# A change to a kernel

A Trainium2 kernel in raw Bass. Each change is traced through the code before it is run; then its result is given, and at the end why.

## The inputs

From the reference program:

~~~python
kernel_name = 'mk_decoder_postln_d1_seqx_r4_98a34b'
~~~

The reference program's inputs, by name, type and shape:

~~~text
x: float32 [4, 512, 256]
ctx_1024: float32 [4, 512, 256]
L0_attn_w_in: float32 [128, 256]
L0_attn_w_out: float32 [256, 128]
L0_attn_w_gate: float32 [256, 256]
L0_attn_b_gate: float32 [256]
L0_attn_log_decay: float32 [64]
L0_attn_frequency: float32 [64]
L0_attn_coupling: float32 [4, 16, 16]
L0_attn_w_mlp1: float32 [1024, 256]
L0_attn_b_mlp1: float32 [1024]
L0_attn_w_mlp2: float32 [256, 1024]
L0_attn_b_mlp2: float32 [256]
L0_attn_ln1_g: float32 [256]
L0_attn_ln1_b: float32 [256]
L0_attn_ln2_g: float32 [256]
L0_attn_ln2_b: float32 [256]
L0_xattn_wq_w: float32 [256, 256]
L0_xattn_wq_b: float32 [256]
L0_xattn_wk_w: float32 [256, 256]
L0_xattn_wk_b: float32 [256]
L0_xattn_wv_w: float32 [256, 256]
L0_xattn_wv_b: float32 [256]
L0_xattn_wo_w: float32 [256, 256]
L0_xattn_wo_b: float32 [256]
L0_ffn_Wr: float32 [48, 256]
L0_ffn_W1: float32 [48, 4, 256, 256]
L0_ffn_b1: float32 [48, 4, 256]
L0_ffn_W2: float32 [48, 4, 256, 64]
L0_ffn_b2: float32 [48, 4, 64]
~~~

## The kernel

This version passes the check below. Parts that the changes do not touch are left out, as marked.

~~~python
from contextlib import ExitStack
import numpy as np
import concourse.bass as bass
from concourse import mybir
F32 = mybir.dt.float32
BF16 = mybir.dt.bfloat16
U32 = mybir.dt.uint32
I32 = mybir.dt.int32
ALU = mybir.AluOpType
ACT = mybir.ActivationFunctionType
AX = mybir.AxisListType
P = 128
B, T, D = 4, 512, 256
TT = T // P
# ... lines 15 to 19 left out
MLP = 1024
MT = MLP // P
NH, HD = 16, 16
GH = 4
NG = NH // GH
# ... lines 25 to 32 left out
E, S = 48, 4
# ... lines 34 to 49 left out
LAST_IN_BANK = [max(n + 1 for n in range(NG * NSH) if n % 3 == u) for u in range(3)]
SHARED_Q = SHARED[::-1]
TILES_OF = [(0, 1), (2,), (3,), ()]
CUTS = [(3, 3), (4, 4), (3, 3), (0, 0)]
MID = 2
def _cut(tiles, cuts):
    banks = [(i, n, heads) for i in tiles
             for n, heads in enumerate(SHARED_Q[i], sum(len(q) for q in SHARED_Q[:i]))]
    return banks[:cuts[0]], banks[cuts[0]:cuts[1]], banks[cuts[1]:]
SCORED = [_cut(tiles, cuts) for tiles, cuts in zip(TILES_OF, CUTS)]
TASKS = {
    (0, 0): ([("query_in", 0, 1), ("query_in", 1, 1)], [], [], []),
    (0, 2): ([], [("bias", 0, 0)], [], []),
    (0, 3): ([], [("query", 0, 1)], [("query", 1, 1)], [("heads", 1, -1)]),
# ... lines 64 to 67 left out
    (2, 1): ([], [("norm", 0, -1)], [], [("heads", 0, 0)]),
# ... lines 69 to 72 left out
IN_TIME = sorted((g + NG * -ahead, j, n, m, name, k, ahead) for (g, j), lists in TASKS.items()
# ... lines 74 to 82 left out
class Signal:
    def __init__(self, sem, per, unit=1):
        self.s, self.per, self.unit = sem, per, unit
    def now(self, b, k):
        return (b * self.per + (self.per + k)) * self.unit
    def before(self, b, k):
        return (b * self.per + k) * self.unit
def build(nc, x, ctx_in, w_in, w_gate, w_out, coupling, w_mlp1, w_mlp2, w_q, w_kv, w_o, w_r,
# ... lines 91 to 96 left out
    with stack:
        def sb(name, shape, dt=F32):
            return stack.enter_context(nc.sbuf_tensor(name, shape, dt))
        def sem(name):
            return stack.enter_context(nc.semaphore(name))
        def signal(name, per, unit=1):
            return Signal(sem(name), per, unit)
        PS = stack.enter_context(nc.psum_tensor("PS", [P, 8 * 512], F32))
        def bank(n, k=1):
            return PS[:, n * 512:(n + k) * 512]
        X = sb("X", [P, B * TT, D])
        Y = sb("Y", [P, B * TT, D])
        A = sb("arena", [P, ARENA])
        ring_a = sb("ring_a", [P, 3, W1C + W2C])
        ident = sb("ident", [P, P])
        identb = sb("identb", [P, P], BF16)
        cos_t = sb("cos_t", [P, C])
        sin_t = sb("sin_t", [P, C])
        sin_u = sb("sin_u", [P, C])
        vec = sb("vec", [P, VCOLS])
        row = sb("row", [P, 6 * D])
        wq_s = sb("wq_s", [P, KT, D])
        wkv_s = sb("wkv_s", [P, KT, 2 * D])
        wo_s = sb("wo_s", [P, KT, D])
        wr_s = sb("wr_s", [P, KT, 64])
        stats = sb("stats", [P, TT, 6])
        mv = sb("mv", [P, TT, 2])
        ve = sb("ve", [P, TT])
        rstd = sb("rstd", [P, TT])
        mhalf = sb("mhalf", [P, TT])
        causal = sb("causal", [P, P], BF16)
        Mx = sb("Mx", [P, 2, TT, GH])
        Mr = sb("Mr", [P, TT, GH])
        nst = sb("nst", [P, 2, TT, GH, NPC], BF16)
# ... lines 131 to 136 stand in the diff
            used[0] += n
            assert used[0] <= ARENA, used
            return A[:, a:a + n]
        wm1_s = carve(KT * MLP).rearrange("p (k n) -> p k n", k=KT)
        wm2_s = carve(MT * D).rearrange("p (k n) -> p k n", k=MT)
        xT2 = carve(KT * T).rearrange("p (k n) -> p k n", k=KT)
        xn = carve(TT * D).rearrange("p (t n) -> p t n", t=TT)
        wi_s = carve(KT * P).rearrange("p (k n) -> p k n", k=KT)
        wg_s = carve(KT * D).rearrange("p (k n) -> p k n", k=KT)
        wc_s = carve(D)
        wout_s = carve(D)
        hid = carve(MT * T).rearrange("p (k n) -> p k n", k=MT)
        mlp_end = used[0]
        cb_s = carve(P)
        decay = carve(T)
        rot = carve(T)
        rot2 = carve(T)
        ysc = carve(T)
        yc = carve(T)
        ys = carve(T)
        xT1 = carve(KT * T).rearrange("p (k n) -> p k n", k=KT)
        gz = carve(TT * D).rearrange("p (t n) -> p t n", t=TT)
        hg = carve(TT * D).rearrange("p (t n) -> p t n", t=TT)
        ph_i = carve(C).bitcast(I32)
# ... lines 161 to 273 left out
        m1 = signal("m1", MT)
        silu = signal("silu", MT)
        m2 = signal("m2", 1)
        ln3 = signal("ln3", 1 + 3 * TT)
        rs3 = signal("rs3", 2)
# ... lines 279 to 291 left out
        kq_in = [signal(f"kq_in{g}", NRD, 16) for g in range(NG)]
        ones = sem("ones")
# ... lines 294 to 296 left out
        smm = signal("smm", NG * NSH)
        mxs = signal("mxs", NG * NSH)
        mneg = signal("mneg", NG * 4)
        ntp = signal("ntp", NG)
        nte = signal("nte", NG * 2)
        stm = signal("stm", NG * NSH)
        exq = signal("exq", NG * NSH)
        msk = signal("msk", NG * TT)
        pvs = signal("pvs", NG * TT)
        oev = signal("oev", NG)
        otp = signal("otp", NG)
        odv = signal("odv", NG * 2)
# ... lines 309 to 382 left out
        spare_banks = [5, 7]
        score_banks, exp_banks = (0, 1, 2), (3, 4)
        def spare(k):
            return bank(spare_banks[k % 2])
        def slots(b, do, first=False, last=False):
            for g in range(NG):
                prev = (b, g - 1) if g > 0 else None if first else (b - 1, NG - 1)
                then = (b, g + 1) if g + 1 < NG else None if last else (b + 1, 0)
# ... lines 391 to 403 left out
        def _(sp):
# ... lines 405 to 411 left out
            sp.dma_start(wm2_s, w_mlp2.rearrange("(k p) n -> p k n", p=P)).then_inc(w_mlp, 16)
# ... lines 413 to 456 left out
            def query_out(b):
                sp.wait_ge(qsd.s, qsd.now(b, KT + 1))
                sp.dma_start(pieces_v[1], qp).then_inc(q_out.s, 16)
            def pieces_in(b, g, n, dst, runs, landed):
                heads = slice(GH * g, GH * g + GH)
                at = GH * (g % 2)
                if g == 0:
                    sp.wait_ge(landed.s, landed.now(b, 1))
                for r, c in enumerate(runs):
                    part = pieces[n, c, g // 2].rearrange("(d h) t -> d h t", d=HD)[:, at:at + GH, :]\
                        .rearrange("d h t -> d (h t)")
                    sp.dma_start(dst[HD * r:HD * r + HD, heads, :].rearrange("p h t -> p (h t)"),
                                 part).then_inc(kq_in[g].s, 16)
            def keys_in(b, g):
                sp.wait_ge(stm.s, stm.before(b, (g + 1) * NSH))
                pieces_in(b, g, 0, KTs, K_PIECES, k_out)
            def queries_in(b, g):
                sp.wait_ge(stm.s, stm.before(b, (g + 1) * NSH))
                pieces_in(b, g, 1, QTs, Q_PIECES, q_out)
            def outputs(b):
                sp.wait_ge(ln4.s, ln4.now(b, 2 + 3 * TT))
                sp.dma_start(x2_v[b], x2b).then_inc(x2o.s, 16)
                sp.dma_start(sums_v[0, b], x2b).then_inc(x2o.s, 16)
            sp.wait_ge(ln2.s, ln2.now(B - 1, 3 * TT))
            sp.wait_ge(res.s, res.now(B - 1, 3))
            tokens_in(0)
            context_in(0)
            sp.wait_ge(b2_split, 2 * NPC - 1)
            for c in range(NPC):
                sp.dma_start(b2_rows[:, c], b2_p[:, c, :]).then_inc(b2_out, 16)
# ... lines 487 to 496 stand in the diff
            sp.wait_ge(m2.s, m2.now(B - 1, 1))
            for g in (2, 3):
                keys_in(0, g)
                queries_in(0, g)
            for b in range(B - 1):
                for g in kq_in:
                    sp.wait_ge(g.s, g.now(b, NRD))
                query_out(b + 1)
                key_out(b + 1)
                if b + 2 < B:
                    tokens_in(b + 2)
                    context_in(b + 2)
                for g in (0, 1):
                    keys_in(b + 1, g)
                    queries_in(b + 1, g)
                if b > 0:
                    outputs(b - 1)
                for g in (2, 3):
                    keys_in(b + 1, g)
                    queries_in(b + 1, g)
            weights(0, 0, second=False)
            sp.wait_ge(vpr.s, vpr.now(B - 1, 2))
            weights(3, 3)
            outputs(B - 2)
# ... lines 521 to 566 left out
        def _(pool):
            for g in (rs1, res, rs2, rs3):
                pool.sem_inc(g.s, g.per)
            pool.sem_inc(yrot.s, yrot.per + 1)
# ... lines 571 to 576 left out
            const(pool.memset(ident[:], 0.0))
# ... lines 578 to 584 left out
            for m in (ident, identb):
# ... lines 586 to 592 left out
            def root(norm, rs, b, k):
                pool.wait_ge(norm.s, norm.now(b, k))
                pool.sem_inc(pool_held, 1)
                pool.tensor_scalar(ve[:], mv[:, :, 1], EPS, None, ALU.add).then_inc(rs.s, 1)
                pool.wait_ge(rs.s, rs.now(b, 1))
                pool.tensor_tensor(rstd[:], ve[:], mhalf[:], ALU.pow).then_inc(rs.s, 1)
# ... lines 599 to 614 left out
            def recurrence(b, then=True):
                rotated(b)
                if then:
                    root(ln1, rs1, b + 1, 2 * TT)
                root(ln2, rs2, b, 2 * TT)
                ahead(b)
            root(ln1, rs1, 0, 2 * TT)
            root(ln1, rs1, 1, 2 * TT)
            root(ln2, rs2, 0, 2 * TT)
            ahead(0)
            with pool.Fori(0, B - 2) as b:
                recurrence(b + 1)
                root(ln3, rs3, b, 1 + 2 * TT)
            recurrence(B - 1, then=False)
            root(ln3, rs3, B - 2, 1 + 2 * TT)
            pool.wait_ge(b2_in, 16)
            for c in range(NPC):
                pool.tensor_copy(b2_p[:, c, :], b2_f).then_inc(b2_split, 1)
                pool.wait_ge(b2_split, 2 * c + 1)
                if c + 1 < NPC:
                    pool.tensor_tensor(b2_f, b2_f, b2_p[:, c, :], ALU.subtract)\
                        .then_inc(b2_split, 1)
                    pool.wait_ge(b2_split, 2 * c + 2)
            pool.wait_ge(hmm.s, hmm.now(B - 1, 1))
            pool.memset(Vb, 0.0).then_inc(vset, 1)
            pool.wait_ge(vset, 1)
            pool.memset(Vb[:, :, :, HD:HD + 1], 1.0).then_inc(vset, 1)
# ... lines 642 to 656 stand in the diff
                xb = X[:, bass.ts(b, TT), :]
                pool.wait_ge(xs_in.s, xs_in.now(b, 1))
                pool.sem_inc(pool_held, 1)
                pool.tensor_tensor(xb, xb, wide(row[:, R_O:R_O + D], TT), ALU.add)\
                    .then_inc(xob.s, 1)
            def pool_slot(b, g, j, prev, then, *steps):
                pool.wait_ge(exq.s, exq.now(b, g * NSH + FIRST[j] + len(SHARED[j])))
                pool.sem_inc(pool_held, 1)
                pool.affine_select(out=pb[j % 2][:, :, 0:P], in_=pb[j % 2][:, :, 0:P],
# ... lines 666 to 671 stand in the diff
                    elif name == "stats":
                        root(ln4, rs4, c, 2 + 2 * TT)
            slots(0, pool_slot, first=True)
            for b in range(1, B - 1):
                slots(b, pool_slot)
            slots(B - 1, pool_slot, last=True)
            root(ln4, rs4, B - 1, 2 + 2 * TT)
            pool.sem_inc(six.s, six.per * six.unit)
            pool.wait_ge(lge.s, lge.now(B - 1, 1))
            pool.wait_ge(xtp.s, xtp.now(B - 1, KT))
            pool.memset(off[0:64, :], 0.0).then_inc(offs, 1)
            pool.memset(off[64:P, :], float(B * T)).then_inc(offs, 1)
            pool.memset(pair_of, 0.0).then_inc(offs, 1)
            for c in range(NPC):
                pool.wait_ge(offs, 3 + c)
                pool.affine_select(out=pair_of, in_=pair_of, compare_op=ALU.not_equal, fill=1.0,
                                   base=-2 * c, pattern=[[-1, 2], [0, CAP]],
                                   channel_multiplier=1).then_inc(offs, 1)
            lo = slice(0, 64)
            pool.wait_ge(topk, VALUES)
            pool.tensor_copy(near_v[lo, :], top_v[64:P, ::-1]).then_inc(far_in, 1)
            pool.wait_ge(topk, ROWS)
            pool.wait_ge(zsum, 48)
            pool.wait_ge(x2o.s, x2o.now(B - 1, 2))
# ... lines 696 to 761 left out
        def _(dve):
            for g in (ln1, rots, gpre, hgs, ln2, ln3):
                dve.sem_inc(g.s, g.per)
# ... lines 765 to 853 left out
                dve.tensor_tensor(yc, yc, ys, ALU.add).then_inc(yrot.s, 1)
            def gate_in(b):
                dve.wait_ge(beta.s, beta.now(b, 2))
                dve.wait_ge(w_gate_s, 32)
                dve.wait_ge(hgs.s, hgs.before(b, 1))
                dve.tensor_tensor(gz, bank(6, 2).rearrange("p (t n) -> p t n", t=TT),
                                  wide(row[:, R_GATE:R_GATE + D], TT), ALU.add)\
                    .then_inc(gpre.s, 1)
            def gate_out(b):
                dve.wait_ge(gact.s, gact.now(b, 1))
                dve.wait_ge(hmm.s, hmm.now(b, 1))
                dve.tensor_tensor(hg, bank(2, 2).rearrange("p (t n) -> p t n", t=TT), gz,
                                  ALU.mult).then_inc(hgs.s, 1)
            def residual(b):
                dve.wait_ge(hgs.s, hgs.now(b, 1))
                dve.tensor_tensor(Y[:, bass.ts(b, TT), :], X[:, bass.ts(b, TT), :], hg,
                                  ALU.add).then_inc(res.s, 1)
            def ln_mid(b):
                dve.wait_ge(res.s, res.now(b, 1))
                statistics(ln2, Y, b * TT, b, 0)
                norm(ln2, rs2, Y, lambda t: xn[:, t, :], b * TT, b, (xt2.s, xt2.before(b, 1)))
            def ln_out(b):
                dve.wait_ge(res.s, res.now(b, 3))
                dve.wait_ge(m2.s, m2.now(b, 1))
# ... lines 878 to 886 stand in the diff
                crossed(b)
                turned_back(b)
                gate_in(b)
                if then:
                    ln_in(b + 1)
                gate_out(b)
                residual(b)
                ln_mid(b)
            ln_in_statistics(1)
            dve.wait_ge(trig, 5)
            rotate(0)
            both_parts(0)
            gate_in(0)
            ln_in_norm(1)
            gate_out(0)
            residual(0)
            ln_mid(0)
# ... lines 904 to 912 stand in the diff
            dve.wait_ge(rows_in, 16)
            dve.tensor_reduce(own[SK:SX, :], ident[SK:SX, SK:SX]
                              .rearrange("p (h c) -> p h c", h=GH), AX.X, ALU.add)\
                .then_inc(owns, 1)
            dve.wait_ge(res.s, res.now(B - 1, 1))
            def rest(read, done, parts, left, bias):
                def step(b, m):
                    dve.wait_ge(read.s, read.now(b, m + 1))
                    dve.wait_ge(done.s, done.before(b, KT + 1))
                    dve.scalar_tensor_tensor(left[:, m, :], spare(m), vec[:, bias + m:bias + m + 1],
                                             parts[:, 0, m, :], ALU.add, ALU.subtract)\
                        .then_inc(done.s, 1)
                return step
            def last_piece(read, done, parts, left):
                def step(b, k):
                    dve.wait_ge(read.s, read.now(b, KT + 1))
                    dve.wait_ge(done.s, done.now(b, KT))
                    dve.tensor_tensor(parts[:, 2], left, parts[:, 1], ALU.subtract)\
                        .then_inc(done.s, 1)
                return step
            def dve_value(b, m):
                dve.wait_ge(vpr.s, vpr.now(b, m + 1))
                dve.wait_ge(vset, 2)
                dve.wait_ge(pvs.s, pvs.before(b, 2 * TT * (m + 1)))
# ... lines 937 to 942 left out
            def maxima(group, banks):
                for i, u, heads in banks:
                    b, g = group
                    w = (i + 1) * P
                    if u == 0:
                        dve.wait_ge(mneg.s, mneg.now(b, 4 * (g - 1)) if g >= 2
                                    else mneg.before(b, 4 * (NG + g - 1)))
                    dve.wait_ge(smm.s, smm.now(b, g * NSH + u + 1))
                    dve.tensor_reduce(Mx[:, g % 2, i, heads[0]:heads[-1] + 1],
                                      bank(score_banks[(g * NSH + u) % 3])[:, 0:len(heads) * w]
                                      .rearrange("p (h n) -> p h n", h=len(heads)),
                                      AX.X, ALU.max).then_inc(mxs.s, 1)
            def negate(b, g):
                m, d = Mx[:, g % 2], nst[:, g % 2]
                dve.wait_ge(mxs.s, mxs.now(b, NSH * (g + 1)))
                dve.wait_ge(ntp.s, ntp.now(b, g - 1) if g >= 2 else ntp.before(b, NG + g - 1))
# ... lines 959 to 988 left out
                dve.wait_ge(ln4.s, ln4.now(b, 2))
                statistics(ln4, x2b, 0, b, 2)
            def dve_norm(b, k):
                norm(ln4, rs4, x2b, lambda t: x2b[:, t, :], 0, b)
            dve_steps = {"key": rest(ksa, ksd, kp, kr, V_K), "query": rest(qsa, qsd, qp, qr, V_Q),
                         "value": dve_value, "split_k": last_piece(ksa, ksd, kp, kr),
                         "split_q": last_piece(qsa, qsd, qp, qr), "output": dve_output,
                         "stats": dve_stats, "norm": dve_norm}
            def dve_do(steps):
                for name, c, k in steps:
                    if name in dve_steps:
                        dve_steps[name](c, k)
            def dve_slot(b, g, j, prev, then, *steps):
                shares = SCORED[j] if then is not None else ([], [], [])
                of = len(SHARED[j])
                half = len(shares[0]) * min(MID, of) // of
                maxima(then, shares[0][:half])
                dve_do(steps[0])
                maxima(then, shares[0][half:])
                if j == 0 and prev is not None:
                    divide(*prev)
                dve_do(steps[1])
                maxima(then, shares[1])
                dve_do(steps[2])
# ... lines 1013 to 1028 stand in the diff
            slots(B - 1, dve_slot, last=True)
            divide(B - 1, NG - 1)
            for m in range(2):
                dve.wait_ge(omm.s, omm.now(B - 1, m + 1))
                if m == 0:
                    dve.wait_ge(xob.s, xob.now(B - 1, 1))
                    dve.wait_ge(x2o.s, x2o.before(B - 1, 2))
                    dve.wait_ge(x2t.s, x2t.before(B - 1, KT))
                pair = slice(2 * m, 2 * m + 2)
                dve.tensor_tensor(x2b[:, pair, :], bank(m).rearrange("p (t n) -> p t n", t=2),
                                  X[:, (B - 1) * TT + 2 * m:(B - 1) * TT + 2 * m + 2, :], ALU.add)\
                    .then_inc(ln4.s, 1)
                dve.wait_ge(ln4.s, ln4.now(B - 1, 3 * m + 1))
                for t in range(2 * m, 2 * m + 2):
                    dve.bn_stats(stats[:, t, :], x2b[:, t, :]).then_inc(ln4.s, 1)
            dve.wait_ge(ln4.s, ln4.now(B - 1, 2 + TT))
            for t in range(TT):
                dve.bn_aggr(mv[:, t, :], stats[:, t, :]).then_inc(ln4.s, 1)
            dve_norm(B - 1, 0)
            dve.wait_ge(x2t.s, x2t.now(B - 1, KT))
            dve.tensor_copy(x2T[:, 1, :], spare(1)).then_inc(x2e.s, 1)
            for g in (hed, hbs, yws):
                dve.sem_inc(g.s, g.per)
            steps = [0]
            def then(ins):
# ... lines 1054 to 1118 left out
            def choose(p):
# ... lines 1120 to 1122 left out
                for h, first in enumerate((off, far_off)):
                    half = slice(h * B * TT // 2, (h + 1) * B * TT // 2)
                    dve.tensor_scalar(chosen[p - NP + KEPT][:, half, :], places, first,
# ... lines 1126 to 1192 left out
        def _(act):
            for g in (xe1, gact, xe2, silu):
                act.sem_inc(g.s, g.per)
# ... lines 1196 to 1213 left out
            def turned_2(b):
                turned(xT2, xt2, xe2, (m1.s, m1.before(b, MT)), V_G2, V_B2, b, 0)
# ... lines 1216 to 1218 left out
            def hidden(b, tiles):
                for m in tiles:
                    act.wait_ge(m1.s, m1.now(b, m + 1))
                    act.wait_ge(m2.s, m2.before(b, 1))
                    act.activation(hid[:, m, :], bank(HIDDEN[m % 4]), ACT.Silu,
                                   bias=vec[:, V_BM + m:V_BM + m + 1]).then_inc(silu.s, 1)
# ... lines 1225 to 1237 left out
            with act.Fori(0, B - 2) as b:
                hidden(b, range(4))
                sigmoid(b + 1)
                hidden(b, range(4, MT))
# ... lines 1242 to 1245 left out
            hidden(B - 2, range(4, MT))
            turned_2(B - 1)
            for g in (xte, ksa, qsa, nte, exq, oev, o2e, x2e, lge):
                act.sem_inc(g.s, g.per)
# ... lines 1250 to 1278 left out
            def exponentials(b, g, j):
                w = T - j * P
                t = g * TT + j
                for n, heads in enumerate(SHARED[j], FIRST[j]):
                    if n == FIRST[j]:
                        act.wait_ge(pvs.s, pvs.now(b, t - 1) if t >= 2
                                    else pvs.before(b, NG * TT + t - 1))
                    act.wait_ge(stm.s, stm.now(b, g * NSH + n + 1))
                    act.activation(
                        pb[j % 2][:, heads[0]:heads[-1] + 1, 0:w],
                        bank(exp_banks[(g * NSH + n) % 2])[:, 0:len(heads) * w]
                        .rearrange("p (h n) -> p h n", h=len(heads)),
                        ACT.Exp, scale=float(HD) ** -0.5).then_inc(exq.s, 1)
                    yield n - FIRST[j] + 1
            def group_out(b, g):
                act.wait_ge(otp.s, otp.now(b, g) if g > 0 else otp.before(b, NG))
                act.wait_ge(pvs.s, pvs.now(b, TT * (g + 1)))
                act.activation(oTs, bank(6), ACT.Copy).then_inc(oev.s, 1)
            act_steps = {"query_in": plain(xtp, xte, aT),
                         "key": first_piece(kpr, ksa, k_out, kp, V_K),
                         "query": first_piece(qpr, qsa, q_out, qp, V_Q),
                         "split_k": middle_piece(ksd, ksa, kp, kr),
                         "split_q": middle_piece(qsd, qsa, qp, qr),
                         "heads": plain(o2t, o2e, oT2), "turn": plain(x2t, x2e, x2T),
                         "logits": act_logits}
            def act_do(steps):
                for name, c, k in steps:
                    if name in act_steps:
                        act_steps[name](c, k)
            def act_slot(b, g, j, prev, then, *steps):
                if j == 0 and prev is not None:
                    group_out(*prev)
                for n in exponentials(b, g, j):
                    if n == min(MID, len(SHARED[j])):
                        act_do(steps[0])
                act_do(steps[1] + steps[2])
                if j == TT - 1 and then is not None:
                    minus_max(*then)
                act_do(steps[3])
            spare_banks[:] = 2, 3
            hidden(B - 1, range(4))
            act_do(early)
            hidden(B - 1, range(4, 6))
# ... lines 1322 to 1327 stand in the diff
            for b in range(1, B - 1):
                slots(b, act_slot)
            slots(B - 1, act_slot, last=True)
            group_out(B - 1, NG - 1)
            act_do([("heads", B - 1, 1), ("turn", B - 1, 0), ("logits", B - 1, 0)])
            for g in (xge, hea, gel):
                act.sem_inc(g.s, g.per)
            act.wait_ge(topk, SHIFTED)
            act.activation(sel_v[0:64, :], sel_v[0:64, :], ACT.Exp, bias=smx[0:64, 1:2],
                           accum_out=smx[0:64, 2:3]).then_inc(wexp, 1)
            def tokens(p):
                act.wait_ge(xgt.s, xgt.now(p, 1))
                act.wait_ge(h1m.s, h1m.before(p, 2))
                act.activation(xgT.rearrange("p k n -> p (k n)"), bank(0)[:, 0:KT * P], ACT.Copy)\
                    .then_inc(xge.s, 1)
            def first_half(p):
                act.wait_ge(h1m.s, h1m.now(p, 1))
                act.wait_ge(htm.s, htm.before(p, 1))
                act.activation(HB[:, 0:512], bank(1), ACT.Copy).then_inc(hea.s, 1)
            def gelu(p):
                for a in range(2):
                    act.wait_ge(hbs.s, hbs.now(p, a + 1))
                    act.activation(hb[:, a * 512:(a + 1) * 512], hb[:, a * 512:(a + 1) * 512],
                                   ACT.Gelu).then_inc(gel.s, 1)
# ... lines 1352 to 1384 left out
        def _(pe):
            for g in (xt1, beta, hmm, xt2, m1, m2):
                pe.sem_inc(g.s, g.per)
            def run_idle(n, at):
                for _ in range(n):
                    pe.matmul(bank(at), identb[:], wide(ident[:].bitcast(BF16), 2), start=True,
                              stop=True, skip_group_check=True)
            def turn(ln, xt, src, b, at, read):
                pe.wait_ge(*read)
                for t in range(TT):
                    pe.wait_ge(ln.s, ln.now(b, 2 * TT + t + 1))
                    for j in range(KT):
                        mm = pe.transpose(bank(at + j)[:, t * P:(t + 1) * P],
                                          src[:, t, j * P:(j + 1) * P], ident[:])
                mm.then_inc(xt.s, 1)
            def turn_1(b):
                turn(ln1, xt1, xn1, b, 4, (silu.s, silu.before(b - 1, MT)))
            def turn_2(b):
                turn(ln2, xt2, xn, b, 0, (xe2.s, xe2.before(b, KT)))
            def project(b, free=None):
# ... lines 1405 to 1410 left out
                if free is not None:
                    pe.wait_ge(ln3.s, free)
                for t in range(TT):
                    for k in range(KT):
                        mm = pe.matmul(PS[:, 6 * 512 + t * D:6 * 512 + (t + 1) * D],
                                       xT1[:, k, t * P:(t + 1) * P], wg_s[:, k, :],
                                       start=(k == 0), stop=(k == KT - 1))
                mm.then_inc(beta.s, 1)
            def mix(b):
                pe.wait_ge(yrot.s, yrot.now(b, 4))
                for t in range(TT):
                    mm = pe.matmul(PS[:, 2 * 512 + t * D:2 * 512 + (t + 1) * D],
                                   yc[:, t * P:(t + 1) * P], wc_s, start=True, stop=True)
                mm.then_inc(hmm.s, 1)
            def mix_parts(b):
                for n, part in enumerate((yc, ys)):
                    pe.wait_ge(yrot.s, yrot.now(b, 2 + 2 * n))
                    for t in range(TT):
                        mm = pe.matmul(PS[:, 2 * 512 + t * D:2 * 512 + (t + 1) * D],
                                       part[:, t * P:(t + 1) * P], wc_s,
                                       start=(n == 0 and t % 2 == 0), stop=(n == 1),
                                       skip_group_check=True)
                mm.then_inc(hmm.s, 1)
            def expand(b, tiles):
                pe.wait_ge(xe2.s, xe2.now(b, KT))
                for m in tiles:
                    pe.wait_ge(silu.s, silu.before(b, MT + m - 3) if m < 4 else silu.now(b, m - 3))
                    for k in range(KT):
# ... lines 1439 to 1444 stand in the diff
                    for m in range(MT):
                        mm = pe.matmul(PS[:, 6 * 512 + t * D:6 * 512 + (t + 1) * D],
                                       hid[:, m, t * P:(t + 1) * P], wm2_s[:, m, :],
                                       start=(m == 0), stop=(m == MT - 1))
                if t == TT - 1:
                    mm.then_inc(m2.s, 1)
            pe.wait_ge(consts, CONSTS)
            run_idle(11, 1)
            turn(ln1, xt1, xn1, 0, 4, (silu.s, MT))
            pe.wait_ge(w_mix, 32)
            pe.matmul(bank(0)[:, 0:D], cb_s, wout_s, start=True, stop=True).then_inc(wc_mm, 1)
            run_idle(3, 1)
            pe.wait_ge(w_in_s, 16)
            pe.wait_ge(w_gate_s, 32)
            project(0)
            run_idle(8, 1)
            pe.wait_ge(wc_mm, 2)
            mix_parts(0)
            turn(ln1, xt1, xn1, 1, 4, (xe1.s, xe1.now(0, KT)))
            run_idle(5, 1)
            project(1)
            turn_2(0)
            pe.wait_ge(w_mlp, 32)
            with pe.Fori(0, B - 2) as b:
                expand(b, range(MT))
                mix(b + 1)
                pe.wait_ge(gpre.s, gpre.now(b + 1, 1))
                shrink(b, range(TT))
                turn_1(b + 2)
                turn_2(b + 1)
                project(b + 2, ln3.now(b, 1))
            expand(B - 2, range(MT))
            mix(B - 1)
            pe.wait_ge(gpre.s, gpre.now(B - 1, 1))
            shrink(B - 2, range(TT))
            turn_2(B - 1)
            for g in (xtp, kpr, qpr, vpr, smm, ntp, stm, pvs, otp, o2t, omm, x2t, lgm):
                pe.sem_inc(g.s, g.per)
            pe.wait_ge(w_att, 16 * 4)
            read_by = {0: None, 1: None}
            def take(k, sig, value):
                if read_by[k % 2] is not None:
                    pe.wait_ge(*read_by[k % 2])
                read_by[k % 2] = (sig.s, value)
                return spare(k)
            def turned(o, src, k):
                for t in range(TT):
                    mm = pe.transpose(o[:, t * P:(t + 1) * P], src[:, t, k * P:(k + 1) * P],
                                      ident[:])
# ... lines 1494 to 1526 left out
            def scores(group, banks):
                for i, u, heads in banks:
                    b, g = group
                    w = (i + 1) * P
                    if u == 0:
                        pe.wait_ge(kq_in[g].s, kq_in[g].now(b, NRD))
                    if u >= 3 or g > 0:
                        pe.wait_ge(mxs.s, mxs.now(b, NSH * g + u - 2))
                    else:
                        pe.wait_ge(mxs.s, mxs.before(b, LAST_IN_BANK[u]))
                    o = bank(score_banks[(g * NSH + u) % 3])
                    pe.matmul(o[:, 0:len(heads) * w].rearrange("p (h n) -> p h n", h=len(heads))
                              [:, :, i * P:w], identb[:], wide(causal[:], len(heads)),
                              start=True, stop=False, skip_group_check=True)
                    for a, h in enumerate(heads):
                        mm = pe.matmul(o[:, a * w:(a + 1) * w],
                                       QTs[0:SK, g * GH + h, i * P:(i + 1) * P],
                                       KTs[0:SK, g * GH + h, 0:w], start=False, stop=True,
                                       skip_group_check=True)
                    mm.then_inc(smm.s, 1)
            def minus_max(b, g):
                pe.wait_ge(mneg.s, mneg.now(b, 4 * (g + 1)))
                o = take(0, nte, nte.now(b, 2 * g + 2)).bitcast(BF16)
                for i in range(TT):
                    mm = pe.transpose(o[SK:SX, i * P:(i + 1) * P],
                                      nst[:, g % 2, i].rearrange("p h c -> p (h c)"), identb[:])
                mm.then_inc(ntp.s, 1)
# ... lines 1554 to 1559 stand in the diff
                        pe.wait_ge(exq.s, exq.now(b, g * NSH + n - 1))
                    else:
                        pe.wait_ge(exq.s, exq.before(b, NG * NSH + n - 1))
                    for a, h in enumerate(heads):
                        mm = pe.matmul(bank(exp_banks[(g * NSH + n) % 2])[:, a * w:(a + 1) * w],
                                       KTs[0:SX, g * GH + h, j * P:(j + 1) * P],
                                       QTs[0:SX, g * GH + h, j * P:T], start=True, stop=True)
                    mm.then_inc(stm.s, 1)
                    yield
            def values(b, g, j):
                pe.wait_ge(msk.s, msk.now(b, g * TT + j + 1))
                if j == 0:
                    pe.wait_ge(oev.s, oev.now(b, g) if g > 0 else oev.before(b, NG))
                    if g % 2 == 0:
                        pe.wait_ge(vev.s, vev.now(b, g // 2 + 1))
                for h in range(GH):
                    mm = pe.matmul(bank(6)[VW * h:VW * (h + 1), j * P:T], Vb[:, j, g * GH + h, :],
                                   pb[j % 2][:, h, 0:T - j * P], start=(j == 0),
                                   stop=(j == TT - 1))
                mm.then_inc(pvs.s, 1)
            def heads_out(b, g):
                pe.wait_ge(oev.s, oev.now(b, g + 1))
                o = take(1, odv, odv.now(b, 2 * g + 2))
                for t in range(TT):
                    mm = pe.transpose(o[:, t * P:(t + 1) * P], oTs[:, t * P:(t + 1) * P], ident[:])
                mm.then_inc(otp.s, 1)
            def pe_heads(b, k):
                pe.wait_ge(odv.s, odv.now(b, NG * (k + 1)))
# ... lines 1588 to 1601 left out
            pe_steps = {"query_in": pe_query_in, "key": pe_key,
                        "query": pe_query, "value": pe_value, "heads": pe_heads,
# ... lines 1604 to 1608 left out
            def output_half(k):
                pe.wait_ge(o2e.s, o2e.now(B - 1, k + 1))
                if k == 0:
                    pe.wait_ge(mxs.s, mxs.now(B - 1, NSH * NG))
# ... lines 1613 to 1620 left out
            def pe_slot(b, g, j, prev, then, *steps):
                shares = SCORED[j] if then is not None else ([], [], [])
                of = len(SHARED[j])
                for n, _ in enumerate(shifted(b, g, j)):
                    scores(then, shares[0][n * len(shares[0]) // of:
                                           (n + 1) * len(shares[0]) // of])
                    if n + 1 == min(MID, of):
                        pe_do(steps[0])
                if j == 0 and prev is not None:
                    heads_out(*prev)
                pe_do(steps[1])
                scores(then, shares[1])
                pe_do(steps[2])
                if j == TT - 1 and then is not None:
                    minus_max(*then)
                if j > 0:
                    values(b, g, j - 1)
                scores(then, shares[2])
                if j == TT - 1:
                    values(b, g, j)
                pe_do(steps[3])
                if then is None and j == TT - 2:
                    output_half(0)
            spare_banks[:] = 2, 3
            expand(B - 1, range(4))
            read_by.update({k: (hgs.s, hgs.now(B - 1, 1)) for k in range(2)})
            pe_do(early)
            expand(B - 1, range(4, 6))
            pe_do(middle)
# ... lines 1650 to 1668 stand in the diff
            slots(B - 1, pe_slot, last=True)
            run_idle(3, 2)
            heads_out(B - 1, NG - 1)
            run_idle(3, 2)
            pe_heads(B - 1, 1)
            run_idle(2, 2)
            output_half(1)
            run_idle(24, 2)
            o = [take(k, x2e, x2e.now(B - 1, KT)) for k in range(KT)]
            for t in range(TT):
                pe.wait_ge(ln4.s, ln4.now(B - 1, 2 + 2 * TT + t + 1))
                for k in range(KT):
                    mm = pe.transpose(o[k][:, t * P:(t + 1) * P], x2b[:, t, k * P:(k + 1) * P],
                                      ident[:])
                    if t == TT - 1:
                        mm.then_inc(x2t.s, 1)
            run_idle(3, 2)
            pe_logits(B - 1, 0)
            for g in (xgt, h1m, htm, y2m):
                pe.sem_inc(g.s, g.per)
            pe.wait_ge(topk, VALUES)
            run_idle(7, 7)
            pe.wait_ge(topk, CHOSEN)
            for a in range(2):
                half = slice(32 * a, 32 * a + 32)
                mm = pe.matmul(bank(0)[CAP * a:CAP * a + CAP, 32:64], sel_i[half, :],
                               ident[half, half], start=True, stop=True)
            mm.then_inc(icm, 1)
            run_idle(2, 7)
            pe.wait_ge(topk, WEIGHED)
            for a in range(2):
                half = slice(32 * a, 32 * a + 32)
                mm = pe.matmul(bank(0)[CAP * a:CAP * a + CAP, 0:32], sel_v[half, :],
                               ident[half, half], start=True, stop=True)
            mm.then_inc(icm, 1)
            run_idle(6, 7)
            pe.wait_ge(topk, TOPK)
            pe.wait_ge(lge.s, lge.now(B - 1, 1))
            def tokens(p, u, r):
                pe.wait_ge(gathered[u], 16 * (r + 1))
                pe.wait_ge(xge.s, xge.before(p, 1))
                for k in range(KT):
                    mm = pe.transpose(bank(0)[:, k * P:(k + 1) * P],
                                      xg[u][:, k * P:(k + 1) * P], ident[:])
# ... lines 1713 to 1725 left out
            def across(p):
                for a in range(2):
                    pe.wait_ge((hea, hed)[a].s, (hea, hed)[a].now(p, 1))
                    pe.wait_ge(hbs.s, hbs.before(p, a + 1))
                    for c in range(4):
                        n = 4 * a + c
                        mm = pe.transpose(bank(3 + a)[:, c * P:(c + 1) * P],
                                          HB[:, n * P:(n + 1) * P], ident[:])
# ... lines 1734 to 1757 left out
            def join_part(b, n, part):
                rows_of = slice(b * TT + 2 * n, b * TT + 2 * n + 2)
                return pe.matmul(bank(SUMS_IN[b][n]), ident[:],
# ... lines 1761 to 1853 left out
~~~

## The check

Each version is built for the chip and then run in the instruction-level simulator with its race detector on. The run must end, and the outputs must be finite and agree with the reference within bounds. A version can fail by a data race, a semaphore race, a deadlock, NaN or inf, wrong values, a read of memory that it has not written, or a refusal by the build. The simulator fills memory that was never written with NaN and refuses most reads of bytes that still belong to an earlier tile.

## Change 1, to the kernel above

~~~diff
--- before.py
+++ after.py
@@ -131,6 +131,7 @@
         own = sb("own", [P, GH])
         zrow = sb("zrow", [P, D])
         rden = sb("rden", [P, TT, GH])
+        exp_first = sb("exp_first", [P, 1])
         used = [0]
         def carve(n):
             a = used[0]
@@ -487,10 +488,10 @@
             key_out(0)
             context_in(1)
             tokens_in(1)
+            query_out(0)
             sp.wait_ge(b2_out, 16 * NPC)
             sp.wait_ge(m1.s, m1.now(B - 1, MT))
             keys_in(0, 0)
-            query_out(0)
             queries_in(0, 0)
             keys_in(0, 1)
             queries_in(0, 1)
@@ -642,15 +643,13 @@
             pool.wait_ge(vset, 2)
             pool.wait_ge(owns, 1)
             pool.wait_ge(m1.s, m1.now(B - 1, MT))
-            for g in range(NG):
-                if g == 2:
-                    pool.wait_ge(m2.s, m2.now(B - 1, 1))
+            def own_rows(g):
                 pool.tensor_copy(KTs[SK:SX, GH * g:GH * g + GH, :],
                                  own[SK:SX, :].unsqueeze(2).to_broadcast([SX - SK, GH, T]))\
                     .then_inc(ones, 1)
-            pool.wait_ge(ones, NG)
-            root(ln3, rs3, B - 1, 1 + 2 * TT)
-            pool.wait_ge(rs3.s, rs3.now(B - 1, 2))
+                pool.wait_ge(ones, g + 1)
+            for g in range(2):
+                own_rows(g)
             for g in (xob, msk, rs4):
                 pool.sem_inc(g.s, g.per)
             def with_bias(b):
@@ -666,6 +665,12 @@
                                    compare_op=ALU.is_ge, fill=0.0, base=0,
                                    pattern=[[0, GH], [1, P]], channel_multiplier=-1)\
                     .then_inc(msk.s, 1)
+                if (b, g) == (0, 0):
+                    pool.wait_ge(m2.s, m2.now(B - 1, 1))
+                    if j < 2:
+                        own_rows(2 + j)
+                    elif j == 2:
+                        root(ln3, rs3, B - 1, 1 + 2 * TT)
                 for name, c, k in steps[0] + steps[1] + steps[2] + steps[3]:
                     if name == "bias":
                         with_bias(c)
@@ -878,9 +883,10 @@
                 xb = X[:, bass.ts(b, TT), :]
                 dve.tensor_tensor(xb, bank(6, 2).rearrange("p (t n) -> p t n", t=TT), xb,
                                   ALU.add).then_inc(ln3.s, 1)
-            def ln_out_norm(b):
+            def ln_out_statistics(b):
                 dve.wait_ge(ln3.s, ln3.now(b, 1))
                 statistics(ln3, X, b * TT, b, 1)
+            def ln_out_norm(b):
                 norm(ln3, rs3, X, lambda t: X[:, b * TT + t, :], b * TT, b)
             def recurrence(b, then=True):
                 rotate(b)
@@ -904,9 +910,11 @@
             with dve.Fori(0, B - 2) as b:
                 recurrence(b + 1)
                 ln_out(b)
+                ln_out_statistics(b)
                 ln_out_norm(b)
             recurrence(B - 1, then=False)
             ln_out(B - 2)
+            ln_out_statistics(B - 2)
             ln_out_norm(B - 2)
             for g in (vev, ksd, qsd, mxs, mneg, odv, ln4):
                 dve.sem_inc(g.s, g.per)
@@ -1013,16 +1021,18 @@
                 maxima(then, shares[2])
                 if j == 2 and then is not None:
                     negate(*then)
+                if (b, g, j) == (0, 0, TT - 1):
+                    ln_out_norm(B - 1)
                 dve_do(steps[3])
             spare_banks[:] = 2, 3
             dve_do(early + middle + late)
-            ln_out(B - 1)
             spare_banks[:] = 5, 7
             for share in SCORED:
                 for banks in share:
                     maxima((0, 0), banks)
             negate(0, 0)
-            ln_out_norm(B - 1)
+            ln_out(B - 1)
+            ln_out_statistics(B - 1)
             slots(0, dve_slot, first=True)
             for b in range(1, B - 1):
                 slots(b, dve_slot)
@@ -1322,6 +1332,7 @@
             act_do(middle)
             hidden(B - 1, range(6, MT))
             act_do(late)
+            act.activation(exp_first[:], ident[:, 0:1], ACT.Exp)
             spare_banks[:] = 5, 7
             minus_max(0, 0)
             slots(0, act_slot, first=True)
@@ -1439,6 +1450,14 @@
                         mm = pe.matmul(bank(HIDDEN[m % 4]), wm1_s[:, k, m * P:(m + 1) * P],
                                        xT2[:, k, :], start=(k == 0), stop=(k == KT - 1))
                     mm.then_inc(m1.s, 1)
+            def shrink_half(b, t, half):
+                per = MT // 2
+                for m in range(half * per, (half + 1) * per):
+                    mm = pe.matmul(PS[:, 6 * 512 + t * D:6 * 512 + (t + 1) * D],
+                                   hid[:, m, t * P:(t + 1) * P], wm2_s[:, m, :],
+                                   start=(m == 0), stop=(m == MT - 1))
+                if (t, half) == (TT - 1, 1):
+                    mm.then_inc(m2.s, 1)
             def shrink(b, tiles):
                 pe.wait_ge(silu.s, silu.now(b, MT))
                 for t in tiles:
@@ -1554,6 +1573,8 @@
             def shifted(b, g, j):
                 w = T - j * P
                 for n, heads in enumerate(SHARED[j], FIRST[j]):
+                    if (b, j, heads[0]) == (0, 0, 0):
+                        pe.wait_ge(ones, g + 1)
                     if j == 0 and heads[0] % 2 == 0:
                         pe.wait_ge(nte.s, nte.now(b, 2 * g + heads[0] // 2 + 1))
                     if n >= 2 or g > 0:
@@ -1650,19 +1671,24 @@
             expand(B - 1, range(6, MT))
             pe_do(late)
             pe.wait_ge(ln3.s, ln3.now(B - 2, 1))
-            shrink(B - 1, range(TT))
+            pe.wait_ge(silu.s, silu.now(B - 1, MT))
+            first_scores = [n for share in SCORED for banks in share for n in banks]
+            spare_banks[:] = 5, 7
+            for t, half in ((0, 0), (0, 1), (1, 0)):
+                shrink_half(B - 1, t, half)
             for k in range(2):
                 pe.wait_ge(*read_by[k])
-            pe.wait_ge(silu.s, silu.now(B - 1, MT))
-            pe.wait_ge(ln3.s, ln3.now(B - 1, 1))
-            read_by.update({0: None, 1: None})
-            spare_banks[:] = 5, 7
-            for share in SCORED:
-                for banks in share:
-                    scores((0, 0), banks)
-            run_idle(5, 4)
+            read_by.update({0: None, 1: (ln3.s, ln3.now(B - 1, 1))})
+            scores((0, 0), first_scores[0:3])
+            shrink_half(B - 1, 1, 1)
+            scores((0, 0), first_scores[3:6])
+            shrink_half(B - 1, 2, 0)
+            scores((0, 0), first_scores[6:9])
+            shrink_half(B - 1, 2, 1)
+            scores((0, 0), first_scores[9:])
+            shrink_half(B - 1, 3, 0)
             minus_max(0, 0)
-            pe.wait_ge(ones, NG)
+            shrink_half(B - 1, 3, 1)
             slots(0, pe_slot, first=True)
             for b in range(1, B - 1):
                 slots(b, pe_slot)
~~~

### Trace

1. Hunks in order.
- H1: new SBUF tensor `exp_first` [128,1].
- H2 (SP): `query_out(0)` moves ahead of the waits on `b2_out` and `m1`.
- H3 (Pool): `own_rows(g)` writes `KTs[SK:SX]`, incrementing `ones`. Groups 0 and 1 stay early. The `m2` wait, `root(ln3, ..., B-1)` and the `rs3` wait leave this place.
- H4 (Pool): slots (0,0,j) wait on `m2`, then run `own_rows(2)`, `own_rows(3)`, `root(ln3)` at j = 0, 1, 2.
- H5, H6 (DVE): `ln_out_norm` is split; the same order holds for b < B-1.
- H7 (DVE): `ln_out(3)` moves after `negate(0,0)`, where its statistics already stood; `ln_out_norm(3)` moves to slot (0,0,3).
- H8 (ACT): an unsignalled Exp from `ident[:, 0:1]` into `exp_first`.
- H9 (PE): `shrink_half`, banks 6 and 7.
- H10 (PE): `shifted` waits `ones >= g+1`.
- H11 (PE): the shrink is interleaved with scores; `read_by[1]` becomes `ln3.now(3,1)`; the waits on `ln3`, `ones` and `run_idle(5, 4)` go.

2. H2. `query_out` waits `qsd.now(0, KT+1)`, reads `qp`, writes DRAM `pieces_v[1]`. The `query` steps lie in `early/middle/late` and need nothing SP issues later. The reader `pieces_in` still waits on `q_out`. Closed.

3. H11, accumulation groups. Output columns: t=0,1 in bank 6, t=2,3 in bank 7. Tile 1's first half starts after tile 0 is complete. Scores between halves use `score_banks` 0,1,2. `minus_max(0,0)` falls between (3,0) and (3,1) and takes `take(0, ...)` = `spare(0)` = bank 5, so the open group in bank 7 keeps its bits. `m2` fires on (3,1), the last matmul; the Trainium skill, PSUM — Partial Sum Buffer, states that matmuls start and complete in program order, so it covers all shrink writes.

4. H11, banks 0 to 2 and 5. Scores overwrite hidden banks only after `silu.now(3, MT)`, kept. Bank 2 as old spare is guarded by `pe.wait_ge(*read_by[k])`, kept. Bank 5 was last read, if at all, by `hidden`, covered by the same `silu` wait. `ln3.now(2,1)` still frees banks 6 and 7 before the shrink.

5. Who writes banks 6 and 7 next, and is `ln_out(3)`'s read of `bank(6, 2)` done? The direct PE wait `ln3.now(B-1,1)` is removed.
- Bank 7 is `spare(1)`. The first `take(1, ...)` waits `read_by[1]` = `ln3.now(3,1)`. Closed.
- Bank 6 is written by `values(0,0,0)`, issued in PE slot j=1. Its waits: `msk.now(0,1)`, `oev.before(0,NG)` (met by the initial `sem_inc`), and, as j=0 and g=0, `vev.now(0,1)`.
- `msk` 1 is incremented by Pool before the new `m2` wait.
- `vev.now(0,1)` comes from `dve_value(0,0)`. `dve_value` waits `pvs.before(b, 2*TT*(m+1))`, met for b=0 initially. SP runs `context_in(0)`, `key_out(0)`, `context_in(1)` in the prologue, so the context is consumed early; whether value(0,0) lies in `dve_do(early + middle + late)` is in left-out lines. If it does, it precedes `ln_out(3)`.

6. Other PE waits before `values(0,0,0)`.
- Slot j=0: `SCORED[0]` covers tiles (0,1), cut (3,3): three banks in share 0, interleaved with `shifted`. `scores((0,1), ...)` has g=1, so `pe.wait_ge(mxs.s, mxs.now(b, NSH*g + u - 2))`.
- For u=0,1,2 these are NSH-2, NSH-1, NSH: maxima of group (0,0), all issued on DVE before `ln_out(3)`.
- For u=3 the wait is `mxs.now(0, NSH+1)`, the first maximum of group (0,1), issued in DVE slot (0,0,0), after `ln_out(3)`.
- When is u=3 issued? If tiles (0,1) have more than three banks, `banks[3:]` is `shares[2]` of slot 0, before slot 1. Otherwise tile 2 begins at n=3, cut (4,4) puts its banks in `shares[0]` of slot 1, issued inside the `shifted` loop, ahead of `values(b, g, j-1)`. `first_scores[9:]` and the cut of 3 imply at least three banks in tiles (0,1). Either way u=3 precedes `values(0,0,0)`.

7. Does that `mxs` increment prove that `ln_out(3)` completed? Between them DVE runs `ln_out_statistics`, whose first line is `dve.wait_ge(ln3.s, ln3.now(b, 1))`: a wait on the completion increment of the bank read. Every later DVE instruction follows it. Chain: `ln_out(3)` → `ln3` wait → maximum (0,1,u=0) → `mxs` → PE → `values`. Bank 6 closes.

8. Deadlock test. PE: scores wait on `kq_in[0]`; SP needs `m1.now(3,MT)`, already done, and its `m2` wait comes only before groups 2, 3. Scores of (0,1) need `kq_in[1]`, also issued before that wait. `minus_max(0,0)` needs `negate(0,0)`, now ahead of `ln_out(3)`, which needs `m2`, sent after `minus_max`. With the old DVE order this would cycle; the new order avoids it. `ones` 1 and 2 need `m1` and `owns`. `ones` 3 and 4 come in Pool slots (0,0,0/1), long before `shifted` at g=2.

9. `root(ln3)` at Pool slot j=2: waits `ln3.now(3, 1+2*TT)`, sent by DVE before its slots. `ln_out_norm(3)` at DVE slot j=3 waits on `rs3`; Pool slot 2 needs `exq` of j=2, which needs PE `shifted(0,0,2)`, needing only DVE work of slots ≤ 1. DVE `steps[3]` of (0,3) comes after the norm. No cycle.

10. Shared `ve`, `rstd`, `mv`, `stats`. The removed `pool.wait_ge(rs3.s, rs3.now(3,2))` ordered the later `root(ln4)`'s write of `ve` after the pow's read. `root(ln4)` waits on `ln4`, incremented on DVE after `ln_out_norm(3)`, which waited for `rs3`. `("norm", 0, -1)` at (2,1) with ahead -1 places the ln4 work in batch 1's slots. Batch 0's slots between statistics and norm touch `Mx`, `nst`, not `mv`, in the printed lines. Readers of normalised `X[3]` come with tokens of batch 3; `tokens_in` is left out.

11. `pool_held`. `root` increments it; it has moved from before slot (0,0,0) to after slot j=2's increment, changing the count order. No printed line waits on `pool_held`. If any waits for a fixed count, the shift changes which increment meets it, but all come from one engine in program order and totals are unchanged after slot 2.

12. `KTs` rows of groups 2, 3: written after `m2`, as before, since they alias `hid`/`wm2_s`. Groups 0, 1 are written after `m1`, unchanged; SP's loads use rows below SK. `shifted` reads them after `ones >= g+1`; `heads[0] == 0` at j=0 hits once per g. Each `ones` increment is followed by Pool's own wait.

13. H8. `ident` was written under `consts`; ACT has long since waited on PE signals issued after `pe.wait_ge(consts, CONSTS)`. `exp_first` has no reader, exp(0 or 1) is finite, and its neighbours use other tensors. Four bytes per partition of growth.

14. Forecast. No printed line yields a fault. The riskiest access is `values(0,0,0)` writing bank 6 against `ln_out(3)`, closed by the `mxs.now(0, NSH+1)` wait behind `dve.wait_ge(ln3.s, ln3.now(b, 1))`. Residual risk lies in unseen `pool_held` waiters, if there are any. A pass is expected.

Verdict before the run: it passes the check (chance of passing: 70 in 100).

### Result

The version failed with a data race.

~~~text
RaceCondition: Serialization hazard (Pool instruction with Q7 core 6 reading SBUF partitions 96-111 then Pool instruction with Q7 core 0 reading SBUF partitions 96-111): the earlier instruction is Pool instruction #59 and engine Pool is only synchronized with Pool instructions through #58 when the current instruction issues; two Q7 cores both reading, or both writing, the same 16 SBUF partitions at the same time can corrupt data and hang the Pool engine (seen on trn2 hardware). Make the Pool engine wait for the earlier instruction's completion before it issues the current one.
Earlier instruction:
I-850 :  PL TensorScalarAffineSelect out=[dt.float32@arena_set+8192:[[21120, 128], [512, 4], [1, 128]]] in=[R[Pool_zero], dt.float32@arena_set+8192:[[21120, 128], [512, 4], [1, 128]]] base=0 pattern=[[0, 4], [1, 128]] channel_multiplier=-1 compare_op=AluOpType.is_ge fill_value=nan  update:S[msk]++1
Current instruction:
I-852 :  PL TensorCopy wait:S[m2]>=5 out=[dt.bfloat16@arena_set+4059136:[[42240, 12], [1, 2048]]] in=[dt.float32@own_set+384:[[4, 12], [1, 4], [0, 512]]]  update:S[ones]++1
~~~

## Trying a fix

The message names Pool #59, I-850, the `affine_select` of `pool_slot`, incrementing `msk`, and I-852, the copy of `own_rows`. Pool is synchronized only through #58. I-850 starts at partition 0, so core 6 reads 96-111; I-852 reads `own` from offset 384 at 4 per partition, partition 96, so core 0 reads the same 16. Its `m2` value 5 is `m2.now(3, 1)`, which proves nothing about I-850. Change 1 set this off by placing `own_rows(2 + j)` behind the select. Slot j = 1 repeats the slip with `own_rows(3)`. Pool must first wait for that slot's `msk` increment. A wait at the head of the new branch covers both copies; the wait on `ones` inside `own_rows` already protects the instruction after each.

~~~diff
--- before.py
+++ after.py
@@ -667,4 +667,5 @@
                     .then_inc(msk.s, 1)
                 if (b, g) == (0, 0):
+                    pool.wait_ge(msk.s, msk.now(b, g * TT + j + 1))
                     pool.wait_ge(m2.s, m2.now(B - 1, 1))
                     if j < 2:
~~~

`msk.now(0, j + 1)` counts the initial `sem_inc` of `msk.per` and every select up to this slot, so the copy cannot issue before that select completes. Pool waits only on its own earlier instruction, so no cycle arises, and no count or space changes. The remaining risk is a second fault hidden by this early stop: the moved `root` with its `pool_held` increment, or the interleaved shrink. A pass is likely. Chance of passing: 80 in 100.

The patched version passed the check.

The run confirms the cause and that the check finds nothing more; the patched version was not run on a chip. The patch cures the fault with the order that both copies lack. It also waits in slots 2 and 3 of (0,0), where no copy follows: slightly more order than needed. What is given up is overlap of Pool's next work with those selects; nothing of the change is lost. The hunks were tested only together.

## Why change 1 failed

The rule comes from the message: two Q7 cores must not both read, or both write, the same 16 partitions at once, even where the tensors differ, as `pb` and `own` do. The Trainium skill, GPSIMD Engine Reference, states that consecutive Pool instructions are no barrier between cores. Before the change the copies followed `pool.wait_ge(vset, 2)`, and `pool.wait_ge(ones, NG)` closed them before the first `affine_select` of `pool_slot`. The message reports corruption and hangs on trn2; no chip run is shown.

The trace in hindsight. Step 12 reached the moved copies and closed on "Each `ones` increment is followed by Pool's own wait". That orders the copy against later Pool instructions only. No step asked what precedes `own_rows(2 + j)` on Pool. The passing kernel fenced these copies on both sides, and the change left groups 2 and 3 without the fence in front, which the hunk and the printed `affine_select` directly above it show together.

Step 12's "they alias `hid`/`wm2_s`" rests on left-out lines. The message's output offset, 4059136 - 96 * 42240 = 4096 bf16 elements into the arena row, puts group 2 at 2048 fp32 elements. That is the start of `wm2_s`, the second tensor carved, if the left-out `KT` is `D // P`. Groups 2 and 3 then end where `wm2_s` ends, so the `hid` half of that alias is false, which does not touch the fault.

Step 14's "No printed line yields a fault" is false. The bank 6 chain of steps 5 to 7 and the `pool_held` shift of step 11 stand unchanged in the patched version, which passed.

To carry over. The Q7 cores are counted from an operand's start partition. Where two Pool instructions start at different partitions, so that different cores both read, or both write, the same 16 partitions, the later one needs a wait or an explicit drain that shows the earlier one complete, even when the tensors differ. When such an instruction is moved, check for that wait or drain in front of it as well as behind it.
